# A change to a kernel

A Trainium2 kernel in raw Bass. Each change is traced through the code before it is run; then its result is given, and at the end why.

## The inputs

From the reference program:

~~~python
kernel_name = 'mk_flamingo_gated_d2_seqx_r8_975eb1'
~~~

The reference program's inputs, by name, type and shape:

~~~text
x: float32 [8, 128, 128]
ctx_1024: float32 [8, 128, 128]
g_xattn: float32 [2]
g_ffn: float32 [2]
L0_xattn_w_q: float32 [128, 128]
L0_xattn_b_q: float32 [128]
L0_xattn_w_k: float32 [128, 128]
L0_xattn_b_k: float32 [128]
L0_xattn_w_v: float32 [128, 128]
L0_xattn_b_v: float32 [128]
L0_xattn_w_o: float32 [128, 128]
L0_xattn_b_o: float32 [128]
L0_ffn_w_gate: float32 [512, 128]
L0_ffn_w_up: float32 [512, 128]
L0_ffn_w_down: float32 [128, 512]
L1_xattn_Wq: float32 [128, 128]
L1_xattn_bq: float32 [128]
L1_xattn_Wk: float32 [128, 128]
L1_xattn_bk: float32 [128]
L1_xattn_Wv: float32 [128, 128]
L1_xattn_bv: float32 [128]
L1_xattn_Wo: float32 [128, 128]
L1_xattn_bo: float32 [128]
L1_ffn_Wg: float32 [16, 128]
L1_ffn_We_gate: float32 [16, 64, 128]
L1_ffn_We_up: float32 [16, 64, 128]
L1_ffn_We_down: float32 [16, 128, 64]
L1_ffn_Ws_gate: float32 [256, 128]
L1_ffn_Ws_up: float32 [256, 128]
L1_ffn_Ws_down: float32 [128, 256]
L1_ffn_Wsg: float32 [1, 128]
~~~

## The kernel

This version passes the check below. Parts that the changes do not touch are left out, as marked.

~~~python
from contextlib import ExitStack
import numpy as np
import concourse.bass as bass
from concourse import mybir
F32 = mybir.dt.float32
BF16 = mybir.dt.bfloat16
ALU = mybir.AluOpType
ACT = mybir.ActivationFunctionType
AX = mybir.AxisListType
B, S, D = 8, 128, 128
# ... lines 11 to 18 stand in the diff
NE, HID, SHARED = 16, 64, 256
NR = NE + 1
NC = (NE * HID + SHARED) // 128
SCALE = float(DK) ** -0.5
EPS = 1e-5
# ... lines 24 to 33 stand in the diff
def build(nc, x, ctxT, aw, fw, lw, sel, ew, out):
    es = ExitStack()
    with es:
        def sb(name, shape, dt=F32):
            return es.enter_context(nc.sbuf_tensor(name, shape, dt))
        def sem(name):
            return es.enter_context(nc.semaphore(name))
        bank = [es.enter_context(nc.psum_tensor(f"bank{i}", [128, 512], F32)) for i in range(8)]
        x_all = sb("x_all", [128, B * D])
        cT = sb("cT", [128, B * S])
        a = sb("a", [128, A_COLS])
        ones_sq = sb("ones_sq", [128, 128])
        maskb = sb("maskb", [128, 128], BF16)
        identb = sb("identb", [128, 128], BF16)
        fws = sb("fws", [128, 3 * INNER])
        lws = sb("lws", [128, L_COLS])
        sels = sb("sels", [3 * NR, NC * 128], BF16)
        ews = sb("ews", [128, NC * 3 * 128 + NR])
        tg = sb("tg", [128, 4])
        stats = sb("stats", [128, B * 6])
        mv = sb("mv", [128, B * 2])
        ve = sb("ve", [128, B])
# ... lines 56 to 71 stand in the diff
        pT = sb("pT", [128, 2, W])
# ... lines 73 to 79 stand in the diff
        fmean = sb("fmean", [128, 3])
        fclip = sb("fclip", [128, 3])
        fscale = sb("fscale", [128, 3])
        fdown = sb("fdown", [128, 1])
        fq32 = sb("fq32", [128, 3 * INNER])
        fq = sb("fq", [128, 3, INNER], BF16)
# ... lines 86 to 91 left out
        f_xqT = sb("f_xqT", [128, B * S], BF16)
        f_sil = kxf[:, 2 * B * D:3 * B * D].rearrange("p (u n) -> p u n", u=2)
        f_h = kxf[:, 3 * B * D:4 * B * D].rearrange("p (u n) -> p u n", u=2)
        f_ah = sb("f_ah", [128, B, 4])
# ... lines 96 to 102 stand in the diff
        s3 = rest1[:, 2:4, :]
        p3, pT3 = sx[:, 0:2, :], sx[:, 2:4, :]
        pn3 = pr[:, 0:2, :]
        m3 = sb("m3", [128, 2, HALF * H])
        l3 = sb("l3", [128, 2, HALF * H])
        n4 = sb("n4", [128, 2, W])
        nT4 = sb("nT4", [128, 2, W])
# ... lines 110 to 120 left out
        whi = sb("whi", [128, B, 3, NR], BF16)
        wr1 = sb("wr1", [128, B, NR])
        wT = sb("wT", [3 * NR, B * S], BF16)
# ... lines 124 to 144 stand in the diff
            return bank[6 if n >= HALF else 6 + n % 2]
        XSTEPS = 4
# ... lines 147 to 154 stand in the diff
            for s in range(2):
                sp.wait_ge(sm["e_res"], s + 1)
                sp.dma_start(out[:, s * W:(s + 1) * W], x_all[:, s * W:(s + 1) * W]).then_inc(sm["stored"], 16)
            sp.wait_ge(sm["stored"], 32)
        @block.gpsimd
        def _(pool):
            nc.gpsimd.memset(identb[:, :], 0.0).then_inc(sm["ident_ok"], 1)
            nc.gpsimd.memset(maskb[:, :], 0.0).then_inc(sm["ident_ok"], 1)
            pool.wait_ge(sm["ident_ok"], 2)
            nc.gpsimd.affine_select(out=identb[:, :], in_=identb[:, :], compare_op=ALU.not_equal, fill=1.0,
                                    base=0, pattern=[[-1, 128]], channel_multiplier=1).then_inc(sm["ident_ok"], 1)
            nc.gpsimd.affine_select(out=maskb[:, :], in_=maskb[:, :], compare_op=ALU.is_ge, fill=MASKED,
                                    base=0, pattern=[[-1, 128]], channel_multiplier=1).then_inc(sm["ident_ok"], 1)
            nc.gpsimd.memset(ones_sq[:, :], 1.0).then_inc(sm["const_ok"], 1)
            nc.gpsimd.memset(mhalf[:, :], -0.5).then_inc(sm["const_ok"], 1)
            nc.gpsimd.memset(top2[:, :, :], 3e38).then_inc(sm["const_ok"], 1)
            pool.wait_ge(sm["const_ok"], 3)
            def rstd_of(r, s):
                hs = slice(s * HALF, (s + 1) * HALF)
                pool.wait_ge(sm[f"ln_mv{s}"], HALF * (r + 1))
                nc.gpsimd.tensor_scalar(ve[:, hs], mv[:, :].rearrange("p (b t) -> p b t", t=2)[:, hs, 1], EPS, None,
# ... lines 176 to 187 stand in the diff
                                    x_all[:, :].rearrange("p (b d) -> p b d", d=D),
                                    gbo[:, :].unsqueeze(1).to_broadcast([128, B, D]), ALU.add).then_inc(sm["x_bo"], 1)
            pool.wait_ge(sm["w_scale"], 1)
            for m in range(3):
                nc.gpsimd.tensor_scalar(fq32[:, bass.ts(m, INNER)], fws[:, bass.ts(m, INNER)], fscale[:, m:m + 1],
                                        MAGIC, ALU.mult, ALU.add).then_inc(sm["w_r32"], 1)
            for m in range(3):
                pool.wait_ge(sm["w_r32"], m + 1)
                nc.gpsimd.tensor_scalar(fq32[:, bass.ts(m, INNER)], fq32[:, bass.ts(m, INNER)], MAGIC, 1.0,
                                        ALU.subtract, ALU.min).then_inc(sm["w_clipd"], 1)
            for m in range(3):
# ... lines 199 to 204 stand in the diff
            for b in range(HALF, B):
                last = nc.gpsimd.tensor_scalar(tok(f_xn, b), tok(x_all, b), mv[:, 2 * b:2 * b + 1], rstd[:, b:b + 1],
                                               ALU.subtract, ALU.mult)
            last.then_inc(sm["f_xn1"], 1)
            pool.wait_ge(sm["gbo3_ok"], 1)
            def bias_into_x(s):
                pool.wait_ge(sm["n3r"], s + 1)
                xs = x_all[:, s * W:(s + 1) * W].rearrange("p (b d) -> p b d", d=D)
                nc.gpsimd.tensor_tensor(xs, xs, gbo3[:, :].unsqueeze(1).to_broadcast([128, HALF, D]),
                                        ALU.add).then_inc(sm["x_bo3"], 1)
            for s in range(2):
                rstd_of(2, s)
                bias_into_x(s)
                rstd_of(3, s)
# ... lines 219 to 265 stand in the diff
            def vo_copy(s):
                act.wait_ge(sm["vop"], s + 1)
# ... lines 268 to 281 stand in the diff
                    kq_copy(0)
                pT_copy(2)
                if not last:
                    exp(n + 1, 1)
# ... lines 286 to 305 stand in the diff
            attn(B - 1, False, True)
            def xqT_copy(s):
                act.wait_ge(sm["f_xqTp"], s + 1)
                nc.scalar.activation(f_xqT[:, s * W:(s + 1) * W], bank[5 * (1 - s)][:, :].bitcast(BF16)[:, 0:W],
                                     ACT.Copy).then_inc(sm["f_xqTs"], 1)
            def silu(n):
                u = n % 2
                act.wait_ge(sm["f_gp"], n + 1)
                nc.scalar.activation(f_sil[:, u, :], bank[1 + u][:, :], ACT.Silu,
                                     scale=f_deq[:, 0, bass.ds(n, 1)]).then_inc(sm["f_silr"], 1)
            def hidden_scale(n):
                u = n % 2
                act.wait_ge(sm["f_hstep"], STEPS2 * n + 3)
                nc.scalar.activation(f_ht[:, u, :], f_h[:, u, :], ACT.Identity,
                                     scale=f_ah[:, n, 2:3]).then_inc(sm["f_htr"], 1)
            def hT_copy(n):
                u = n % 2
                act.wait_ge(sm["f_hTp"], n + 1)
                nc.scalar.activation(f_hqT[:, u, :], bank[5][:, :].bitcast(BF16)[:, 0:INNER],
                                     ACT.Copy).then_inc(sm["f_hTs"], 1)
            def xT3_copy(s):
                act.wait_ge(sm["t3p"], s + 1)
                nc.scalar.activation(nT3[:, s, :], bank[7][:, :], ACT.Copy).then_inc(sm["t3s"], 1)
            def exp3(s):
                act.wait_ge(sm["s3r"], s + 1)
                nc.scalar.activation(p3[:, s, :], s3[:, s, :], ACT.Exp, scale=SCALE).then_inc(sm["p3r"], 1)
            def pT3_copy(s):
                act.wait_ge(sm["pt3p"], s + 1)
                nc.scalar.activation(pT3[:, s, :], bank[7][:, :], ACT.Copy).then_inc(sm["pt3s"], 1)
            def xT4_copy(s):
                act.wait_ge(sm["t4p"], s + 1)
                nc.scalar.activation(nT4[:, s, :], bank[5 + 2 * s][:, :], ACT.Copy).then_inc(sm["t4s"], 1)
            def logits_copy(s):
                act.wait_ge(sm["lgp"], s + 1)
                nc.scalar.activation(lg[:, s * HALF:(s + 1) * HALF, :],
                                     bank[5 + 2 * s][:, 0:HALF * NR].rearrange("p (b e) -> p b e", e=NR),
                                     ACT.Copy).then_inc(sm["lgs"], 1)
# ... lines 343 to 346 left out
            def wT_copy(s):
                act.wait_ge(sm["wTp"], s + 1)
                nc.scalar.activation(wT[:, s * W:(s + 1) * W], bank[5 + 2 * s][:, :].bitcast(BF16)[0:3 * NR, 0:W],
                                     ACT.Copy).then_inc(sm["wTs"], 1)
# ... lines 351 to 386 left out
            for k in range(2 * NC):
# ... lines 388 to 403 left out
                elif k == 9:
                    wT_copy(1)
        @block.vector
        def _(dve):
# ... lines 408 to 412 left out
            def wait_rstd(r, s):
                dve.wait_ge(sm[f"ln_mv{s}"], HALF * (r + 1))
                dve.wait_ge(sm[f"ln_rstd{s}"], r + 1)
# ... lines 416 to 423 stand in the diff
            def normalize_half(s):
                wait_rstd(0, s)
                for b in range(HALF):
                    last = normalize(xn[:, s, b * D:(b + 1) * D], HALF * s + b)
# ... lines 428 to 478 stand in the diff
                V.bn_stats(tok(stats, n, 6), tok(x_all, n)).then_inc(sm[f"ln_stats{s}"], 1)
            def attn(n, before, before2, half=0):
                def top(j):
                    dve.wait_ge(sm["a_S"], 4 * n + j + 1)
                    V.tensor_reduce(mx[:, j, :], bank[j][:, :].rearrange("p (h k) -> p h k", h=4), AX.X,
                                    ALU.max).then_inc(sm["a_mx"], 1)
                def sub(j):
                    dve.wait_ge(sm["a_mx"], 4 * n + j + 1)
                    if before:
                        dve.wait_ge(sm["a_exp"], 4 * n + j - 3)
                    V.tensor_tensor(sx[:, j, :].rearrange("p (h k) -> p h k", h=4),
                                    bank[j][:, :].rearrange("p (h k) -> p h k", h=4),
                                    mx[:, j, :].unsqueeze(2).to_broadcast([128, 4, S]),
                                    ALU.subtract).then_inc(sm["a_sub"], 1)
# ... lines 493 to 510 stand in the diff
                attn(n, True, True, 0)
            for n in range(HALF + 2, B):
                attn(n, True, True, 1)
            aggregate(1, 0)
            residual(B - 2)
            layer_stats(B - 2, 1)
            def x_normalize(s):
                wait_rstd(1, s)
                for b in range(s * HALF, (s + 1) * HALF):
                    last = normalize(f_xn[:, b * D:(b + 1) * D], b)
                last.then_inc(sm[f"f_xn{s}"], 1)
            def x_quantize(s):
                hs = slice(s * HALF, (s + 1) * HALF)
                at = lambda k: XSTEPS * s + k - 1
# ... lines 525 to 529 left out
                dve.wait_ge(sm["f_xstep"], at(2))
                V.tensor_scalar(f_a[:, 1, hs], f_a[:, 0, hs], QMIN, 1.0 / 127.0, ALU.max, ALU.mult)\
                    .then_inc(sm["f_xstep"], 1)
                dve.wait_ge(sm["f_xstep"], at(3))
                V.reciprocal(f_a[:, 2, hs], f_a[:, 1, hs]).then_inc(sm["f_xstep"], 1)
                V.tensor_scalar(f_deq[:, 0, hs], f_a[:, 1, hs], fclip[:, 0:1], None, ALU.mult).then_inc(sm["f_deqr"], 1)
                V.tensor_scalar(f_deq[:, 1, hs], f_a[:, 1, hs], fclip[:, 1:2], None, ALU.mult).then_inc(sm["f_deqr"], 1)
                dve.wait_ge(sm["f_xstep"], at(4))
                V.tensor_tensor(seqs(f_t), seqs(f_xn), f_a[:, 2, hs].unsqueeze(2).to_broadcast([128, HALF, D]),
                                ALU.mult).then_inc(sm["f_xstep"], 1)
                dve.wait_ge(sm["f_xstep"], at(5))
                V.tensor_scalar(cols(f_xq), cols(f_t), MAGIC, MAGIC, ALU.add, ALU.subtract).then_inc(sm["f_xqr"], 1)
# ... lines 542 to 544 left out
            def hidden_round(n):
                u = n % 2
                dve.wait_ge(sm["f_htr"], n + 1)
                V.tensor_scalar(f_hq[:, u, :], f_ht[:, u, :], MAGIC, MAGIC,
                                ALU.add, ALU.subtract).then_inc(sm["f_hqr"], 1)
            def ffn_residual(n):
                dve.wait_ge(sm["f_yp"], n + 1)
                V.scalar_tensor_tensor(tok(x_all, n), down_bank(n)[:, 0:D], f_ah[:, n, 3:4], tok(x_all, n),
                                       ALU.mult, ALU.add).then_inc(sm["f_res"], 1)
            def ffn_stats(n):
                dve.wait_ge(sm["f_res"], n + 1)
                V.bn_stats(tok(stats, n, 6), tok(x_all, n)).then_inc(sm[f"ln_stats{n // HALF}"], 1)
            def ffn(n, before, before2):
                u = n % 2
                at = lambda k: STEPS2 * n + k
                dve.wait_ge(sm["f_up"], n + 1)
                dve.wait_ge(sm["f_silr"], n + 1)
                V.scalar_tensor_tensor(f_h[:, u, :], bank[3 + u][:, :], f_deq[:, 1, bass.ds(n, 1)], f_sil[:, u, :],
                                       ALU.mult, ALU.mult).then_inc(sm["f_hr"], 1)
# ... lines 564 to 566 left out
                dve.wait_ge(sm["f_hstep"], at(1))
# ... lines 568 to 578 left out
            def layer1_normalize(r, dst, s, done):
                wait_rstd(r, s)
                for b in range(HALF):
                    last = normalize(dst[:, s, b * D:(b + 1) * D], HALF * s + b)
# ... lines 583 to 609 left out
                V.scalar_tensor_tensor(xs, bank[7][:, :], tg[:, 1:2], xs, ALU.mult, ALU.add).then_inc(sm["x3r"], 1)
# ... lines 611 to 698 left out
            for k in range(2 * NC):
# ... lines 700 to 702 left out
                V.tensor_tensor(e_t[:, u, :], e_sil[:, u, :], bank[2 + u][:, :], ALU.mult).then_inc(sm["e_tr"], 1)
# ... lines 704 to 707 left out
                V.tensor_tensor(e_h[:, u, :], e_t[:, u, :], bank[4 + u][:, :], ALU.mult).then_inc(sm["e_hr"], 1)
# ... lines 709 to 712 left out
                elif k == 4:
                    residual3(1)
                elif k == 5:
                    layer1_normalize(3, n4, 1, "n4r")
                elif k == 7:
                    router_pick(1)
                elif k == 8:
                    router_weights(1)
                if k == NC:
                    moe_residual(0)
            moe_residual(1)
# ... lines 724 to 769 stand in the diff
            def scores(n):
                for j in range(NB):
                    rows = slice(32 * j, 32 * j + 32)
                    mm(bank[j][:, :], qT[rows, n * S:(n + 1) * S], km[rows, n, :, :].rearrange("p v t -> p (v t)"),
# ... lines 774 to 782 stand in the diff
                last.then_inc(sm["vop"], 1)
# ... lines 784 to 840 stand in the diff
            attn(B - 1, False, True)
            def xq_transposes(s):
                pe.wait_ge(sm["f_xqr"], s + 1)
                for b in range(s * HALF, (s + 1) * HALF):
                    c = b - s * HALF
                    last = nc.tensor.transpose(bank[5 * (1 - s)][:, :].bitcast(BF16)[:, c * S:(c + 1) * S],
                                               f_xq[:, b * D:(b + 1) * D], identb[:, :])
                last.then_inc(sm["f_xqTp"], 1)
            pe.wait_ge(sm["a_Ts"], 4 * B)
            xq_transposes(0)
            def gate_up(n):
# ... lines 852 to 855 left out
                for m, done in enumerate(("f_gp", "f_up")):
                    mm(bank[1 + 2 * m + u][:, :], f_xqT[:, bass.ts(n, S)], fq[:, m, :],
                       start=True, stop=True).then_inc(sm[done], 1)
            def h_transposes(n):
# ... lines 860 to 863 left out
                for c in range(4):
                    last = nc.tensor.transpose(bank[5][:, :].bitcast(BF16)[:, c * S:(c + 1) * S],
                                               f_hq[:, u, c * 128:(c + 1) * 128], identb[:, :])
                last.then_inc(sm["f_hTp"], 1)
            def down(n):
# ... lines 869 to 874 left out
                for c in range(4):
                    last = mm(down_bank(n)[:, 0:D], f_hqT[:, u, c * S:(c + 1) * S], fq[:, 2, c * D:(c + 1) * D],
                              start=(c == 0), stop=(c == 3))
                last.then_inc(sm["f_yp"], 1)
            def each(s, f):
                for b in range(HALF):
                    last = f(b, slice(b * S, (b + 1) * S))
                return last
            def x3_transposes(s):
                pe.wait_ge(sm["n3r"], s + 1)
                each(s, lambda b, c: nc.tensor.transpose(bank[7][:, c], n3[:, s, c], ident)).then_inc(sm["t3p"], 1)
            def scores3_bias(s):
                if s == 1:
                    pe.wait_ge(sm["t3s"], 2)
                mm(bank[7 * s][:, :], lws[:, L_BQ:L_BQ + 128], kb[:, s, :], start=True, stop=False)
            def scores3(s):
                pe.wait_ge(sm["t3s"], s + 1)
                each(s, lambda b, c: mm(bank[7 * s][:, c], nT3[:, s, c], kq[:, s, c],
                                        start=False, stop=(b == HALF - 1))).then_inc(sm["s3p"], 1)
            def p3_transposes(s):
                pe.wait_ge(sm["pn3r"], s + 1)
                each(s, lambda b, c: nc.tensor.transpose(bank[7][:, c], pn3[:, s, c], ident)).then_inc(sm["pt3p"], 1)
            def y3_proj(s):
                pe.wait_ge(sm["pt3s"], s + 1)
                each(s, lambda b, c: mm(bank[7][:, c], pT3[:, s, c], vo[:, s, c],
                                        start=True, stop=True)).then_inc(sm["y3p"], 1)
# ... lines 901 to 933 left out
            def down_proj(k):
                s, c, u = k // NC, k % NC, k % 2
                pe.wait_ge(sm["e_hr"], k + 1)
                for b in range(HALF):
                    last = mm(bank[6 + s][:, b * D:(b + 1) * D], e_h[:, u, b * S:(b + 1) * S], expert(c)[2],
# ... lines 939 to 977 left out
            pe.wait_ge(sm["ld_e"], 16)
# ... lines 979 to 982 left out
            pe.wait_ge(sm["ld_s"], 16)
            spread_weights(0)
            for k in range(2 * NC):
# ... lines 986 to 994 left out
                elif k == 3:
                    y3_proj(1)
                elif k == 5:
                    x4_transposes(1)
                elif k == 6:
                    logits(1)
                elif k == 8:
                    w_transposes(1)
def kernel(**inputs):
    import concourse.bacc as bacc
    import ml_dtypes
# ... lines 1006 to 1011 stand in the diff
        return w.reshape(-1, 128, D).transpose(2, 0, 1)
    def down_chunks(w):
        return w.T.reshape(-1, 128, D).transpose(1, 0, 2)
    x = i["x"].transpose(1, 0, 2).reshape(S, B * D)
# ... lines 1016 to 1025 stand in the diff
    lw = np.concatenate([
        i["L1_xattn_Wq"], i["L1_xattn_Wk"].T, i["L1_xattn_Wv"].T, i["L1_xattn_Wo"].T, sees,
        all_rows(i["L1_xattn_bo"]), np.broadcast_to(i["L1_xattn_bq"].reshape(D, 1), (D, 128)),
        i["L1_xattn_bk"].reshape(D, 1), i["L1_xattn_bv"].reshape(D, 1)], axis=1)
    owner = np.minimum(np.arange(NC * 128) // HID, NE)
    sel = np.tile((np.arange(NR)[:, None] == owner[None, :]), (3, 1)).astype(ml_dtypes.bfloat16)
    gate = chunks(np.concatenate([i["L1_ffn_We_gate"].reshape(NE * HID, D), i["L1_ffn_Ws_gate"]]))
    up = chunks(np.concatenate([i["L1_ffn_We_up"].reshape(NE * HID, D), i["L1_ffn_Ws_up"]]))
    down = down_chunks(np.concatenate([i["L1_ffn_We_down"].transpose(1, 0, 2).reshape(D, NE * HID),
                                       i["L1_ffn_Ws_down"]], axis=1))
    ew = np.concatenate([np.stack([gate, up, down], axis=2).reshape(128, NC * 3 * 128),
                         i["L1_ffn_Wg"].T, i["L1_ffn_Wsg"].T], axis=1)
# ... lines 1038 to 1046 left out
~~~

## The check

Each version is built for the chip and then run in the instruction-level simulator with its race detector on. The run must end, and the outputs must be finite and agree with the reference within bounds. A version can fail by a data race, a semaphore race, a deadlock, NaN or inf, wrong values, a read of memory that it has not written, or a refusal by the build. The simulator fills memory that was never written with NaN and refuses most reads of bytes that still belong to an earlier tile.

## Change 1, to the kernel above

~~~diff
--- before.py
+++ after.py
@@ -11,8 +11,6 @@
 H, DK = 16, 8
 NB = 4
 HG = H // NB
-VH = 8 * 128
-DIAG = 128 + DK
 INNER = 512
 KEYS = 8
 HALF = 4
@@ -24,10 +22,11 @@
 QMIN = 1e-5
 MAGIC = 1.5 * 2.0 ** 23
 MASKED = -1e30
-A_WQ, A_WK, A_WV, A_WO, A_ID, A_BO, A_BV = (128 * k for k in range(7))
-A_BQ, A_BK, A_GX, A_GF = 896, 897, 898, 900
-A_MK = 902
-A_COLS = 906
+A_WQ, A_WK, A_ID = 0, 128, 256
+A_BQ, A_BK, A_GX, A_GF, A_MK = 384, 385, 386, 388, 390
+A_1 = 394
+A_WV, A_WO, A_BO, A_BV = (A_1 + 128 * k for k in range(4))
+A_COLS = A_1 + 512
 L_WQ, L_WK, L_WV, L_WO, L_SEES, L_BO, L_BQ = (128 * k for k in range(7))
 L_BK, L_BV = 896, 897
 L_COLS = 898
@@ -56,16 +55,18 @@
         mhalf = sb("mhalf", [128, B])
         rstd = sb("rstd", [128, B])
         ident = a[:, A_ID:A_ID + 128]
-        values = sb("values", [128, B * D])
-        vm = sb("vm", [128, VH + VH + 128])
+        vz = sb("vz", [128, B, NB, HG, 32])
+        ob = sb("ob", [128, NB, 32])
         W = HALF * 128
         xn = sb("xn", [128, 2, W])
         xnT = sb("xnT", [128, 2, W])
         full = sb("full", [128, 4, W])
         rest1 = sb("rest1", [128, 4, W])
         qT = sb("qT", [128, B * S])
+        kT = sb("kT", [128, B * S])
         km = sb("km", [128, B, HG, S])
-        kT = sb("kT", [128, B * S])
+        vraw = rest1[:, 0:2, :].rearrange("p u n -> p (u n)")
+        raw3 = full
         mx = sb("mx", [128, NB, 4])
         sx = sb("sx", [128, NB, W])
         pr = sb("pr", [128, NB, W])
@@ -73,7 +74,6 @@
         gbo = sb("gbo", [128, D])
         gbo3 = sb("gbo3", [128, D])
         table = sb("table", [128, 2])
-        lsum = sb("lsum", [128, S])
         rl = sb("rl", [128, S])
         oT = sb("oT", [128, S])
         fabs = sb("fabs", [128, 3])
@@ -96,7 +96,8 @@
         f_ht = kxf[:, 4 * B * D:5 * B * D].rearrange("p (u n) -> p u n", u=2)
         f_hq = sb("f_hq", [128, 2, INNER], BF16)
         f_hqT = sb("f_hqT", [128, 2, INNER], BF16)
-        kb, vb = xn, xnT
+        kb = sb("kb", [128, 2, W])
+        vb = sb("vb", [128, 2, W])
         kq = sb("kq", [128, 2, W])
         vo = sb("vo", [128, 2, W])
         n3, nT3 = full[:, 0:2, :], full[:, 2:4, :]
@@ -124,21 +125,29 @@
         e_sil = full[:, 0:2, :]
         e_t = xnT
         e_h = rest1[:, 0:2, :]
-        names = """ld_x ld_c0 ld_c1 ld_a ld_f ld_l ld_s ld_e stored ident_ok const_ok gates_ok v_proj v_ok
+        names = """ld_x0 ld_x1 ld_c0 ld_c1 ld_a1 ld_a2 ld_f ld_l ld_s ld_e stored ident_ok const_ok gates_ok v_proj v_raw v_ok vz_zero ob_zero ob_ok
             ln_stats0 ln_stats1 ln_mv0 ln_mv1 ln_ve0 ln_ve1 ln_rstd0 ln_rstd1
-            a_xn a_xT a_xTs k_proj q_proj q_ok k_ok km_ok
-            gbo_ok gbo3_ok x_bo x_bo3 vm_zero vm_ok a_vm a_S a_mx a_sub a_exp a_T a_Ts a_PV a_ls a_rl a_on a_y a_res
+            a_xn a_xT a_xTs k_proj k_ok q_proj q_ok km_ok raw_ok
+            gbo_ok gbo3_ok x_bo x_bo3 a_S a_mx a_sub a_exp a_T a_Ts a_PV a_rl a_on a_y a_res
             w_abs w_sum w_mean w_clip w_scale w_deq w_r32 w_clipd w_q
             f_xn0 f_xn1 f_xstep f_deqr f_xqr f_xqTp f_xqTs f_gp f_up f_silr f_hr f_hstep f_htr f_hqr
             f_hTp f_hTs f_yp f_res
-            k3p k3s v3p v3s kqp kqs vop vos n3r t3p t3s s3p m3r s3r p3r l3r r3r pn3r pt3p pt3s y3p x3r
+            k3s v3s kqp kqs vop vos n3r t3p t3s s3p m3r s3r p3r l3r r3r pn3r pt3p pt3s y3p x3r
             n4r t4p t4s lgp lgs r_top r_two r_rest r_chosen r_le r_ex r_exc r_den r_rden r_wt r_split wTp wTs
             e_Gp e_gp e_up e_silr e_tr e_hr e_yp e_res""".split()
         sm = {n: sem(n) for n in names}
         block = es.enter_context(nc.Block())
-        def diagonal(u, half):
-            at = u * VH + 64 * half
-            return vm[:, at:at + 8 * DIAG].rearrange("p (h e) -> p h e", e=DIAG)[:, :, 0:DK]
+        def values_of(b):
+            flat = vz[:, b, :, :, :].rearrange("p j v e -> p (j v e)")
+            return bass.AP(flat.tensor, flat.offset,
+                           [list(flat.ap[0]), [HG * 32 + DK, NB], [32, HG], [1, DK]])
+        def job(n, j):
+            return 4 * n + j + min(max(n - 1, 0), 4)
+        def tile_copies(i):
+            for n in range(1, 5):
+                if i == job(n, NB):
+                    return "raw_ok", n
+            return "a_Ts", i + 1 - sum(i > job(n, NB) for n in range(1, 5))
         def tok(t, n, w=128):
             return t[:, bass.ts(n, w)]
         def down_bank(n):
@@ -147,8 +156,9 @@
         STEPS2 = 4
         @block.sync
         def _(sp):
-            sp.dma_start(x_all[:, :], x).then_inc(sm["ld_x"], 16)
-            sp.dma_start(a[:, :], aw).then_inc(sm["ld_a"], 16)
+            sp.dma_start(x_all[:, 0:W], x[:, 0:W]).then_inc(sm["ld_x0"], 16)
+            sp.dma_start(a[:, 0:A_1], aw[:, 0:A_1]).then_inc(sm["ld_a1"], 16)
+            sp.dma_start(x_all[:, W:2 * W], x[:, W:2 * W]).then_inc(sm["ld_x1"], 16)
             sp.dma_start(fws[:, :], fw).then_inc(sm["ld_f"], 16)
             sp.wait_ge(sm["ld_f"], 16)
             sp.dma_start(ews[:, :], ew).then_inc(sm["ld_e"], 16)
@@ -176,12 +186,24 @@
                                         ALU.add).then_inc(sm[f"ln_ve{s}"], 1)
                 pool.wait_ge(sm[f"ln_ve{s}"], r + 1)
                 nc.gpsimd.tensor_tensor(rstd[:, hs], ve[:, hs], mhalf[:, hs], ALU.pow).then_inc(sm[f"ln_rstd{s}"], 1)
-            nc.gpsimd.memset(vm[:, :], 0.0).then_inc(sm["vm_zero"], 1)
+            nc.gpsimd.memset(vz[:, :, :, :, :], 0.0).then_inc(sm["vz_zero"], 1)
+            nc.gpsimd.memset(ob[:, :, :], 0.0).then_inc(sm["ob_zero"], 1)
             rstd_of(0, 0)
             rstd_of(0, 1)
-            pool.wait_ge(sm["vm_zero"], 1)
-            for u in range(2):
-                nc.gpsimd.memset(diagonal(u, 1 - u), 1.0).then_inc(sm["vm_ok"], 1)
+            pool.wait_ge(sm["ob_zero"], 1)
+            for j in range(NB):
+                nc.gpsimd.memset(ob[:, j, DK * j:DK * (j + 1)], 1.0).then_inc(sm["ob_ok"], 1)
+            def spread_values(s):
+                pool.wait_ge(sm["ld_a2"], 16)
+                pool.wait_ge(sm["vz_zero"], 1)
+                pool.wait_ge(sm["v_raw"], s + 1)
+                for b in range(HALF * s, HALF * (s + 1)):
+                    nc.gpsimd.tensor_tensor(values_of(b),
+                                            vraw[:, b * D:(b + 1) * D].rearrange("p (j v d) -> p j v d", j=NB, v=HG),
+                                            a[:, A_BV:A_BV + D].rearrange("p (j v d) -> p j v d", j=NB, v=HG),
+                                            ALU.add).then_inc(sm["v_ok"], 1)
+            spread_values(0)
+            spread_values(1)
             pool.wait_ge(sm["gbo_ok"], 1)
             pool.wait_ge(sm["a_xn"], 2)
             nc.gpsimd.tensor_tensor(x_all[:, :].rearrange("p (b d) -> p b d", d=D),
@@ -199,6 +221,14 @@
                 pool.wait_ge(sm["w_clipd"], m + 1)
                 nc.gpsimd.tensor_scalar(fq[:, m, :], fq32[:, bass.ts(m, INNER)], -1.0, None,
                                         ALU.max).then_inc(sm["w_q"], 1)
+            pool.wait_ge(sm["ld_l"], 16)
+            for i in range(4):
+                product, done, s = ((kb, "k3s"), (vb, "v3s"))[i % 2] + (i // 2,)
+                pool.wait_ge(sm["raw_ok"], i + 1)
+                nc.gpsimd.tensor_tensor(product[:, s, :].rearrange("p (b t) -> p b t", b=HALF),
+                                        raw3[:, i, :].rearrange("p (b t) -> p b t", b=HALF),
+                                        lws[:, L_SEES:L_SEES + S].unsqueeze(1).to_broadcast([128, HALF, S]),
+                                        ALU.mult).then_inc(sm[done], 1)
             rstd_of(1, 0)
             rstd_of(1, 1)
             pool.wait_ge(sm["ln_rstd1"], 2)
@@ -219,47 +249,46 @@
         @block.scalar
         def _(act):
             act.dma_start(cT[:, 0:W], ctxT[:, 0:W]).then_inc(sm["ld_c0"], 16)
+            act.dma_start(a[:, A_1:A_COLS], aw[:, A_1:A_COLS]).then_inc(sm["ld_a2"], 16)
             act.dma_start(cT[:, W:2 * W], ctxT[:, W:2 * W]).then_inc(sm["ld_c1"], 16)
             act.dma_start(lws[:, :], lw).then_inc(sm["ld_l"], 16)
             act.dma_start(sels[:, :], sel).then_inc(sm["ld_s"], 16)
-            act.wait_ge(sm["ld_a"], 16)
+            act.wait_ge(sm["ld_a1"], 16)
             nc.scalar.activation(tg[:, :], a[:, A_GX:A_GX + 4], ACT.Tanh).then_inc(sm["gates_ok"], 1)
-            act.wait_ge(sm["gates_ok"], 1)
-            nc.scalar.activation(gbo[:, :], a[:, A_BO:A_BO + D], ACT.Copy, scale=tg[:, 0:1]).then_inc(sm["gbo_ok"], 1)
             def k_copy(s):
                 act.wait_ge(sm["k_proj"], s + 1)
-                nc.scalar.activation(kT[:, s * W:(s + 1) * W], bank[2 * s][:, :], ACT.Identity,
+                nc.scalar.activation(kT[:, s * W:(s + 1) * W], bank[4 + 3 * s][:, :], ACT.Identity,
                                      bias=a[:, A_BK:A_BK + 1]).then_inc(sm["k_ok"], 1)
             def q_copy(s):
                 act.wait_ge(sm["q_proj"], s + 1)
-                nc.scalar.activation(qT[:, s * W:(s + 1) * W], bank[2 * s + 1][:, :], ACT.Identity,
+                nc.scalar.activation(qT[:, s * W:(s + 1) * W], bank[5][:, :], ACT.Identity,
                                      bias=a[:, A_BQ:A_BQ + 1]).then_inc(sm["q_ok"], 1)
+            def v_copy(s):
+                act.wait_ge(sm["v_proj"], s + 1)
+                nc.scalar.activation(vraw[:, s * W:(s + 1) * W], bank[4 + 3 * s][:, :],
+                                     ACT.Copy).then_inc(sm["v_raw"], 1)
             def xT_copy(s):
                 act.wait_ge(sm["a_xT"], s + 1)
-                nc.scalar.activation(xnT[:, s, :], bank[6 + s][:, :], ACT.Copy).then_inc(sm["a_xTs"], 1)
+                nc.scalar.activation(xnT[:, s, :], bank[6][:, :], ACT.Copy).then_inc(sm["a_xTs"], 1)
             k_copy(0)
             xT_copy(0)
             q_copy(0)
             k_copy(1)
             xT_copy(1)
+            v_copy(0)
             q_copy(1)
+            v_copy(1)
+            act.wait_ge(sm["gates_ok"], 1)
+            act.wait_ge(sm["ld_a2"], 16)
+            nc.scalar.activation(gbo[:, :], a[:, A_BO:A_BO + D], ACT.Copy, scale=tg[:, 0:1]).then_inc(sm["gbo_ok"], 1)
             act.wait_ge(sm["ld_l"], 16)
             nc.scalar.activation(gbo3[:, :], lws[:, L_BO:L_BO + D], ACT.Copy,
                                  scale=tg[:, 1:2]).then_inc(sm["gbo3_ok"], 1)
-            def sums_copy(n, u):
-                act.wait_ge(sm["a_PV"], 4 * n + 2 * u + 2)
-                nc.scalar.activation(lsum[64 * u:64 * u + 64, :], bank[6 + u][64 - 64 * u:128 - 64 * u, 0:S],
-                                     ACT.Copy).then_inc(sm["a_ls"], 1)
             def exp(n, j, first=False):
                 act.wait_ge(sm["a_sub"], 4 * n + j + 1)
                 if not first:
-                    act.wait_ge(sm["a_T"], 4 * n + j - 3)
+                    act.wait_ge(sm["a_T"], job(n - 1, j) + 1)
                 nc.scalar.activation(pr[:, j, :], sx[:, j, :], ACT.Exp, scale=SCALE).then_inc(sm["a_exp"], 1)
-            def masked_values(n, u, first=False):
-                if not first:
-                    act.wait_ge(sm["a_PV"], 4 * n - 2 + 2 * u)
-                nc.scalar.activation(diagonal(u, u), values[:, bass.ds(n * D + 64 * u, 64)]
-                                     .rearrange("p (h e) -> p h e", e=DK), ACT.Copy).then_inc(sm["a_vm"], 1)
             def kq_copy(s):
                 act.wait_ge(sm["kqp"], s + 1)
                 nc.scalar.activation(kq[:, s, :], bank[s][:, :], ACT.Copy).then_inc(sm["kqs"], 1)
@@ -268,14 +297,21 @@
                 nc.scalar.activation(vo[:, s, :], bank[2 + s][:, :], ACT.Copy).then_inc(sm["vos"], 1)
             def attn(n, first, last):
                 def pT_copy(j):
-                    act.wait_ge(sm["a_T"], 4 * n + j + 1)
+                    act.wait_ge(sm["a_T"], job(n, j) + 1)
                     if not first or j >= 2:
                         act.wait_ge(sm["a_PV"], 4 * n + j - 1)
-                    nc.scalar.activation(pT[:, j % 2, :], bank[4 + j % 2][:, :], ACT.Copy).then_inc(sm["a_Ts"], 1)
+                    nc.scalar.activation(pT[:, j % 2, :], bank[4 + job(n, j) % 2][:, :],
+                                         ACT.Copy).then_inc(sm["a_Ts"], 1)
+                def layer1_copy():
+                    i = n - 1
+                    act.wait_ge(sm["a_T"], job(n, NB) + 1)
+                    act.wait_ge(sm["ld_l"], 16)
+                    nc.scalar.activation(raw3[:, i, :], bank[4 + job(n, NB) % 2][:, :], ACT.Identity,
+                                         bias=lws[:, (L_BK, L_BV)[i % 2]:(L_BK, L_BV)[i % 2] + 1])\
+                        .then_inc(sm["raw_ok"], 1)
                 pT_copy(0)
                 exp(n, 3, first)
                 pT_copy(1)
-                masked_values(n, 1, first)
                 if not last:
                     exp(n + 1, 0)
                 if last:
@@ -286,20 +322,16 @@
                 else:
                     kq_copy(1)
                 pT_copy(3)
-                sums_copy(n, 0)
+                if 1 <= n <= 4:
+                    layer1_copy()
                 if not last:
-                    masked_values(n + 1, 0)
                     exp(n + 1, 2)
                 else:
                     nc.scalar.activation(table[:, 0:1], tg[:, 0:1], ACT.Silu)
                     vo_copy(0)
                     vo_copy(1)
-                sums_copy(n, 1)
             for j in range(3):
                 exp(0, j, True)
-            act.wait_ge(sm["v_ok"], 2)
-            act.wait_ge(sm["vm_ok"], 2)
-            masked_values(0, 0, True)
             attn(0, True, False)
             for n in range(1, B - 1):
                 attn(n, False, False)
@@ -416,8 +448,8 @@
             def normalize(dst, n):
                 return V.tensor_scalar(dst, tok(x_all, n), mv[:, bass.ds(2 * n, 1)], rstd[:, bass.ds(n, 1)],
                                        ALU.subtract, ALU.mult)
-            dve.wait_ge(sm["ld_x"], 16)
             for s in range(2):
+                dve.wait_ge(sm[f"ld_x{s}"], 16)
                 for b in range(s * HALF, (s + 1) * HALF):
                     V.bn_stats(stats[:, 6 * b:6 * b + 6], x_all[:, b * D:(b + 1) * D]).then_inc(sm[f"ln_stats{s}"], 1)
                 aggregate(0, s)
@@ -428,51 +460,34 @@
                 last.then_inc(sm["a_xn"], 1)
             def k_masked(s):
                 dve.wait_ge(sm["k_ok"], s + 1)
+                dve.wait_ge(sm["ld_a1"], 16)
                 for v in range(HG):
                     V.tensor_scalar(km[:, HALF * s:HALF * (s + 1), v, :],
                                     kT[:, s * W:(s + 1) * W].rearrange("p (b t) -> p b t", b=HALF),
                                     a[:, A_MK + v:A_MK + v + 1], None, ALU.mult).then_inc(sm["km_ok"], 1)
-            def layer1_masked(s):
-                for p, done, b, product, bias in (("k3p", "k3s", 6, kb, L_BK), ("v3p", "v3s", 4, vb, L_BV)):
-                    dve.wait_ge(sm[p], s + 1)
-                    V.scalar_tensor_tensor(product[:, s, :].rearrange("p (b t) -> p b t", b=HALF),
-                                           bank[b + s][:, :].rearrange("p (b t) -> p b t", b=HALF),
-                                           lws[:, bias:bias + 1],
-                                           lws[:, L_SEES:L_SEES + S].unsqueeze(1).to_broadcast([128, HALF, S]),
-                                           ALU.add, ALU.mult).then_inc(sm[done], 1)
             normalize_half(0)
             k_masked(0)
             normalize_half(1)
-            k_masked(1)
             dve.wait_ge(sm["ld_f"], 16)
             V.tensor_reduce(fabs[:, :], fws[:, :].rearrange("p (m n) -> p m n", m=3), AX.X, ALU.add,
                             apply_absolute_value=True).then_inc(sm["w_abs"], 1)
-            for s in range(2):
-                dve.wait_ge(sm["v_proj"], s + 1)
-                V.tensor_tensor(values[:, s * W:(s + 1) * W].rearrange("p (b d) -> p b d", d=D),
-                                bank[4 + s][:, :].rearrange("p (b d) -> p b d", d=D),
-                                a[:, A_BV:A_BV + D].unsqueeze(1).to_broadcast([128, HALF, D]),
-                                ALU.add).then_inc(sm["v_ok"], 1)
-            dve.wait_ge(sm["ld_l"], 16)
-            layer1_masked(0)
-            dve.wait_ge(sm["w_sum"], 1)
-            V.tensor_scalar(fmean[:, :], bank[0][:, 0:3], 1.0 / (INNER * D), None, ALU.mult).then_inc(sm["w_mean"], 1)
-            dve.wait_ge(sm["w_mean"], 1)
-            V.tensor_scalar(fclip[:, :], fmean[:, :], QMIN, None, ALU.max).then_inc(sm["w_clip"], 1)
-            dve.wait_ge(sm["w_clip"], 1)
-            V.reciprocal(fscale[:, :], fclip[:, :]).then_inc(sm["w_scale"], 1)
-            V.tensor_tensor(fdown[:, :], fclip[:, 2:3], tg[:, 2:3], ALU.mult).then_inc(sm["w_deq"], 1)
-            layer1_masked(1)
+            k_masked(1)
+            def weight_scales():
+                dve.wait_ge(sm["w_sum"], 1)
+                V.tensor_scalar(fmean[:, :], bank[7][:, 0:3], 1.0 / (INNER * D), None, ALU.mult).then_inc(sm["w_mean"], 1)
+                dve.wait_ge(sm["w_mean"], 1)
+                V.tensor_scalar(fclip[:, :], fmean[:, :], QMIN, None, ALU.max).then_inc(sm["w_clip"], 1)
+                dve.wait_ge(sm["w_clip"], 1)
+                V.reciprocal(fscale[:, :], fclip[:, :]).then_inc(sm["w_scale"], 1)
+                V.tensor_tensor(fdown[:, :], fclip[:, 2:3], tg[:, 2:3], ALU.mult).then_inc(sm["w_deq"], 1)
             def heads_out(n):
-                dve.wait_ge(sm["a_ls"], 2 * n + 2)
-                V.reciprocal(rl[:, :], lsum[:, :]).then_inc(sm["a_rl"], 1)
+                dve.wait_ge(sm["a_PV"], 4 * n + 4)
+                V.reciprocal(rl[:, :], bank[6 + n % 2][:, S:2 * S]).then_inc(sm["a_rl"], 1)
                 dve.wait_ge(sm["a_rl"], n + 1)
-                for u in range(2):
-                    V.tensor_tensor(oT[64 * u:64 * u + 64, :], bank[6 + u][64 * u:64 * u + 64, 0:S],
-                                    rl[64 * u:64 * u + 64, :], ALU.mult).then_inc(sm["a_on"], 1)
+                V.tensor_tensor(oT[:, :], bank[6 + n % 2][:, 0:S], rl[:, :], ALU.mult).then_inc(sm["a_on"], 1)
             def residual(n):
                 dve.wait_ge(sm["a_y"], n + 1)
-                V.scalar_tensor_tensor(tok(x_all, n), bank[7][:, S:2 * S], tg[:, 0:1], tok(x_all, n),
+                V.scalar_tensor_tensor(tok(x_all, n), bank[6 + n % 2][:, 2 * S:3 * S], tg[:, 0:1], tok(x_all, n),
                                        ALU.mult, ALU.add).then_inc(sm["a_res"], 1)
             def layer_stats(n, s):
                 dve.wait_ge(sm["a_res"], n + 1)
@@ -493,18 +508,20 @@
                 top(0)
                 sub(0)
                 top(1)
+                if before2:
+                    residual(n - 2)
                 sub(1)
                 top(2)
+                if before2:
+                    layer_stats(n - 2, half)
                 sub(2)
                 top(3)
                 sub(3)
-                if before2:
-                    residual(n - 2)
                 if before:
                     heads_out(n - 1)
-                if before2:
-                    layer_stats(n - 2, half)
-            dve.wait_ge(sm["x_bo"], 1)
+                if n == 0:
+                    weight_scales()
+                    dve.wait_ge(sm["x_bo"], 1)
             attn(0, False, False)
             attn(1, True, False)
             for n in range(2, HALF + 2):
@@ -724,46 +741,55 @@
         @block.tensor
         def _(pe):
             mm = nc.tensor.matmul
-            pe.wait_ge(sm["ld_a"], 16)
-            pe.wait_ge(sm["const_ok"], 3)
+            def free_tile_bank(i):
+                if i == 0:
+                    pe.wait_ge(sm["v_raw"], 1)
+                elif i == 1:
+                    pe.wait_ge(sm["q_ok"], 2)
+                else:
+                    pe.wait_ge(sm[tile_copies(i - 2)[0]], tile_copies(i - 2)[1])
+            pe.wait_ge(sm["ld_a1"], 16)
+            def x_transposes(s):
+                pe.wait_ge(sm["a_xn"], s + 1)
+                if s == 1:
+                    pe.wait_ge(sm["a_xTs"], 1)
+                for b in range(HALF):
+                    last = nc.tensor.transpose(bank[6][:, b * S:(b + 1) * S], xn[:, s, b * D:(b + 1) * D], ident)
+                last.then_inc(sm["a_xT"], 1)
             def q_proj(s):
-                pe.wait_ge(sm["a_xn"], s + 1)
-                for b in range(HALF):
-                    last = nc.tensor.transpose(bank[6 + s][:, b * S:(b + 1) * S], xn[:, s, b * D:(b + 1) * D], ident)
-                last.then_inc(sm["a_xT"], 1)
                 pe.wait_ge(sm["a_xTs"], s + 1)
-                mm(bank[2 * s + 1][:, :], a[:, A_WQ:A_WQ + D], xnT[:, s, :], start=True, stop=True)\
+                if s == 1:
+                    pe.wait_ge(sm["q_ok"], 1)
+                mm(bank[5][:, :], a[:, A_WQ:A_WQ + D], xnT[:, s, :], start=True, stop=True)\
                     .then_inc(sm["q_proj"], 1)
             def k_proj(s):
                 pe.wait_ge(sm[f"ld_c{s}"], 16)
-                mm(bank[2 * s][:, :], a[:, A_WK:A_WK + D], cT[:, s * W:(s + 1) * W], start=True, stop=True)\
+                mm(bank[4 + 3 * s][:, :], a[:, A_WK:A_WK + D], cT[:, s * W:(s + 1) * W], start=True, stop=True)\
                     .then_inc(sm["k_proj"], 1)
-            k_proj(0)
-            q_proj(0)
-            k_proj(1)
-            q_proj(1)
-            for s in range(2):
+            def v_proj(s):
+                pe.wait_ge(sm["ld_a2"], 16)
+                pe.wait_ge(sm["k_ok"], s + 1)
                 for b in range(HALF):
-                    last = mm(bank[4 + s][:, b * D:(b + 1) * D], cT[:, (HALF * s + b) * S:(HALF * s + b + 1) * S],
+                    last = mm(bank[4 + 3 * s][:, b * D:(b + 1) * D],
+                              cT[:, (HALF * s + b) * S:(HALF * s + b + 1) * S],
                               a[:, A_WV:A_WV + D], start=True, stop=True)
                 last.then_inc(sm["v_proj"], 1)
-            pe.wait_ge(sm["ld_l"], 16)
-            for s in range(2):
-                if s == 1:
-                    pe.wait_ge(sm["w_abs"], 1)
-                    pe.wait_ge(sm["k_ok"], 1)
-                    mm(bank[0][:, 0:3], ones_sq[:, :], fabs[:, :], start=True, stop=True).then_inc(sm["w_sum"], 1)
-                pe.wait_ge(sm["a_xTs"], s + 1)
-                mm(bank[6 + s][:, :], lws[:, L_WK:L_WK + D], cT[:, s * W:(s + 1) * W],
-                   start=True, stop=True).then_inc(sm["k3p"], 1)
-                pe.wait_ge(sm["v_ok"], s + 1)
-                mm(bank[4 + s][:, :], lws[:, L_WV:L_WV + D], cT[:, s * W:(s + 1) * W],
-                   start=True, stop=True).then_inc(sm["v3p"], 1)
+            def weight_sums():
+                pe.wait_ge(sm["const_ok"], 3)
+                pe.wait_ge(sm["w_abs"], 1)
+                pe.wait_ge(sm["v_raw"], 2)
+                mm(bank[7][:, 0:3], ones_sq[:, :], fabs[:, :], start=True, stop=True).then_inc(sm["w_sum"], 1)
+            def layer1_proj(i):
+                n, weights = i + 1, (L_WK, L_WV)[i % 2]
+                pe.wait_ge(sm["ld_l"], 16)
+                free_tile_bank(job(n, NB))
+                mm(bank[4 + job(n, NB) % 2][:, :], lws[:, weights:weights + D], cT[:, (i // 2) * W:(i // 2 + 1) * W],
+                   start=True, stop=True).then_inc(sm["a_T"], 1)
             def y_proj(n):
-                pe.wait_ge(sm["a_on"], 2 * n + 2)
-                mm(bank[7][:, S:2 * S], oT[:, :], a[:, A_WO:A_WO + D], start=True, stop=True).then_inc(sm["a_y"], 1)
-            def score_mask(n, j, first):
-                if not first:
+                pe.wait_ge(sm["a_on"], n + 1)
+                mm(bank[6 + n % 2][:, 2 * S:3 * S], oT[:, :], a[:, A_WO:A_WO + D], start=True, stop=True).then_inc(sm["a_y"], 1)
+            def score_mask(n, j):
+                if n:
                     pe.wait_ge(sm["a_sub"], 4 * n + j - 3)
                 mm(bank[j][:, :], identb[:, :], maskb[:, :].unsqueeze(1).to_broadcast([128, 4, S]),
                    start=True, stop=False)
@@ -774,9 +800,11 @@
                        start=False, stop=True).then_inc(sm["a_S"], 1)
             def keys_times_queries(s):
                 pe.wait_ge(sm["a_sub"], 4 * B - 3 + s)
+                pe.wait_ge(sm["k3s"], s + 1)
                 mm(bank[s][:, :], lws[:, L_WQ:L_WQ + D], kb[:, s, :], start=True, stop=True).then_inc(sm["kqp"], 1)
             def values_times_outputs(s):
                 pe.wait_ge(sm["a_sub"], 4 * B - 1 + s)
+                pe.wait_ge(sm["v3s"], s + 1)
                 for b in range(HALF):
                     last = mm(bank[2 + s][:, b * D:(b + 1) * D], vb[:, s, b * S:(b + 1) * S],
                               lws[:, L_WO:L_WO + D], start=True, stop=True)
@@ -784,57 +812,70 @@
             def attn(n, first, last_one):
                 def next_mask(j):
                     if not last_one:
-                        score_mask(n + 1, j, False)
-                        if j == NB - 1:
-                            scores(n + 1)
+                        score_mask(n + 1, j)
                     else:
                         (keys_times_queries, values_times_outputs)[j // 2](j % 2)
                 def transposes(j):
+                    i = job(n, j)
                     pe.wait_ge(sm["a_exp"], 4 * n + j + 1)
-                    if not first or j >= 2:
-                        pe.wait_ge(sm["a_Ts"], 4 * n + j - 1)
+                    free_tile_bank(i)
                     for g in range(4):
-                        last = nc.tensor.transpose(bank[4 + j % 2][:, g * S:(g + 1) * S],
+                        last = nc.tensor.transpose(bank[4 + i % 2][:, g * S:(g + 1) * S],
                                                    pr[:, j, g * S:(g + 1) * S], ident)
                     last.then_inc(sm["a_T"], 1)
                 def pv(j):
-                    u = j // 2
                     pe.wait_ge(sm["a_Ts"], 4 * n + j + 1)
-                    if j % 2 == 0:
-                        pe.wait_ge(sm["a_vm"], 2 * n + u + 1)
-                        if not first:
-                            if u == 0:
-                                pe.wait_ge(sm["a_on"], 2 * n - 1)
-                            else:
-                                pe.wait_ge(sm["a_res"], n)
-                    for g in range(4):
-                        h = 4 * j + g
-                        last = mm(bank[6 + u][:, 0:S], vm[:, h * 128:(h + 1) * 128], pT[:, j % 2, g * S:(g + 1) * S],
-                                  start=(h % 8 == 0), stop=(h % 8 == 7))
+                    if j == 0 and n >= 2:
+                        pe.wait_ge(sm["a_res"], n - 1)
+                    for g in range(HG):
+                        probs = pT[:, j % 2, g * S:(g + 1) * S]
+                        out_rows = slice(32 * g, 32 * g + 32)
+                        mm(bank[6 + n % 2][out_rows, 0:S], vz[:, n, j, g, :], probs,
+                           start=(j == 0), stop=(j == NB - 1), skip_group_check=True)
+                    for g in range(HG):
+                        probs = pT[:, j % 2, g * S:(g + 1) * S]
+                        out_rows = slice(32 * g, 32 * g + 32)
+                        last = mm(bank[6 + n % 2][out_rows, S:2 * S], ob[:, j, :], probs,
+                                  start=False, stop=(j == NB - 1), skip_group_check=True)
                     last.then_inc(sm["a_PV"], 1)
                 transposes(0)
                 next_mask(0)
                 transposes(1)
                 next_mask(1)
                 pv(0)
-                if not first:
-                    y_proj(n - 1)
                 transposes(2)
                 next_mask(2)
                 pv(1)
                 next_mask(3)
+                if not last_one:
+                    if n + 1 == HALF:
+                        pe.wait_ge(sm["q_ok"], 2)
+                        pe.wait_ge(sm["km_ok"], 2 * HG)
+                    scores(n + 1)
                 transposes(3)
                 pv(2)
+                if 1 <= n <= 4:
+                    layer1_proj(n - 1)
+                if not first:
+                    y_proj(n - 1)
                 pv(3)
+            k_proj(0)
+            x_transposes(0)
+            k_proj(1)
+            q_proj(0)
             pe.wait_ge(sm["ident_ok"], 4)
-            pe.wait_ge(sm["w_mean"], 1)
-            pe.wait_ge(sm["km_ok"], 2 * HG)
-            pe.wait_ge(sm["q_ok"], 2)
             for j in range(NB):
-                score_mask(0, j, True)
+                score_mask(0, j)
+            pe.wait_ge(sm["q_ok"], 1)
+            pe.wait_ge(sm["km_ok"], HG)
             scores(0)
-            pe.wait_ge(sm["k3s"], 2)
-            pe.wait_ge(sm["v3s"], 2)
+            x_transposes(1)
+            v_proj(0)
+            q_proj(1)
+            v_proj(1)
+            weight_sums()
+            pe.wait_ge(sm["v_ok"], B)
+            pe.wait_ge(sm["ob_ok"], NB)
             attn(0, True, False)
             for n in range(1, B - 1):
                 attn(n, False, False)
@@ -1006,6 +1047,8 @@
     from concourse.bass_utils import run_bass_kernel_spmd
     i = {k: np.asarray(v) for k, v in inputs.items()}
     f32 = np.float32
+    def out_rows(w):
+        return w.reshape(NB, HG, DK, D).transpose(1, 0, 2, 3).reshape(D, D)
     def all_rows(v):
         return np.broadcast_to(v.reshape(1, -1), (128, v.size))
     def chunks(w):
@@ -1016,10 +1059,11 @@
     ctxT = i["ctx_1024"].transpose(2, 0, 1).reshape(D, B * S)
     of_group = (np.arange(D)[:, None] // DK % HG == np.arange(HG)[None, :]).astype(f32)
     aw = np.concatenate([
-        i["L0_xattn_w_q"].T, i["L0_xattn_w_k"].T, i["L0_xattn_w_v"].T, i["L0_xattn_w_o"].T,
-        np.eye(128, dtype=f32), all_rows(i["L0_xattn_b_o"]), all_rows(i["L0_xattn_b_v"]),
+        i["L0_xattn_w_q"].T, i["L0_xattn_w_k"].T, np.eye(128, dtype=f32),
         i["L0_xattn_b_q"].reshape(D, 1), i["L0_xattn_b_k"].reshape(D, 1),
-        all_rows(i["g_xattn"]), all_rows(i["g_ffn"]), of_group], axis=1)
+        all_rows(i["g_xattn"]), all_rows(i["g_ffn"]), of_group,
+        i["L0_xattn_w_v"].T, out_rows(i["L0_xattn_w_o"].T),
+        all_rows(i["L0_xattn_b_o"]), all_rows(i["L0_xattn_b_v"])], axis=1)
     fw = np.concatenate([i["L0_ffn_w_gate"].T, i["L0_ffn_w_up"].T,
                          down_chunks(i["L0_ffn_w_down"]).reshape(128, INNER)], axis=1)
     sees = (np.arange(D)[:, None] // DK == np.arange(S)[None, :] % H).astype(f32)
~~~

### Trace

1. Hunks, in order.
 - Constants: `aw` columns repacked, split at `A_1 = 394`.
 - Buffers: `values`, `vm`, `lsum` go. `vz`, `ob`, `kb`, `vb` come. `kT` moves ahead of `km`. `vraw` aliases `rest1[:, 0:2]`, `raw3` aliases `full`.
 - Semaphores and helpers `values_of`, `job`, `tile_copies`.
 - Sync and scalar loads split into `ld_x0/x1`, `ld_a1/a2`.
 - Pool: zeroes `vz` and `ob`, writes ones, `spread_values`, layer-1 masked products.
 - Scalar: projection copies from banks 4, 5, 6, 7; `layer1_copy`; `sums_copy` and `masked_values` removed.
 - Vector: `weight_scales` moved, `heads_out` and `residual` on bank `6 + n % 2`.
 - Tensor: new prologue, column-tiled `pv`, `layer1_proj`.
 - Host: `out_rows` and the `aw` order.

2. Host layout. Weights take 0 and 128, `ident` 256; bq 384, bk 385, gates 386 to 389, masks 390 to 393, then Wv 394, Wo 522, bo 650, bv 778, end 906. The constants give the same numbers. `tg` reads 386:390, inside the first load. ACT waits `ld_a1` before it, DVE waits `ld_a1` in `k_masked`, PE waits `ld_a1` at its start and `ld_a2` in `v_proj`, Pool waits `ld_a2`.

3. Does `values_of` match the head order? The step for j is 4*32+8 = 136, for v 32, so head 4j+v lands at `vz[b, j, v, 8j:8j+8]`. The first element (j=0, v=0) is at 0, the last block (3, 3) at 408+96 = 504 to 511, inside 512. The `pv` output row is 32v+8j+d, and `out_rows` transposes (j, v, d) to (v, j, d). `ob[:, j, 8j:8j+8] = 1` puts that head's sum on the same rows. The index maths agrees.

4. Accumulation bits. For j=0 the four value matmuls write partitions 32g..32g+31 with start. The Trainium skill's PSUM page says a start clears the whole bank over the quadrants written, so all four quadrants are clear before any sum matmul. Sums at columns 128:256 with `start=False` therefore overwrite at j=0 and add at j=1..3. No later start touches this bank until `y_proj(n)`, which waits `a_on >= n+1`, after both regions were read. All `pv` matmuls use K=128, one row tile, with different column tiles. That is sound.

5. Output bank reuse. For n=2, `pv(0)` waits `a_res >= 1`, the residual of item 0 in bank 6; for n=7 it waits 6, item 5 in bank 7. Bank 6 at n=0: the x transposes were copied by `a_xTs` 2, waited by `q_proj(1)`. Bank 7 at n=1 held `weight_sums`, read by DVE for `fmean`, and `pv` has no wait for that. Is it ordered? `transposes(0)` of n=1 waits `a_exp >= 5`, that exp waits `a_sub >= 5`, and DVE issues that sub after `weight_scales`, where it waited `w_mean`. The chain closes it.

6. Prologue banks. Bank 4: `k_proj(0)`, `k_ok` 1, `v_proj(0)`, `v_raw` 1, then job 0 waits `v_raw` 1. Bank 5: `q_proj(0)`, `q_ok` 1, `q_proj(1)`, then job 1 waits `q_ok` 2. Bank 7: `k_ok` 2 before `v_proj(1)`, `v_raw` 2 before the sums. ACT copy order is k0, x0, q0, k1, x1, v0, q1, v1. PE order is k0, x0, k1, q0, scores 0, x1, v0, q1, v1. PE's `km_ok >= 4` needs only k0 and DVE's first half. No cycle appears.

7. Jobs. n=0: 0..3; n=1: 4..7 plus layer-1 8; n=2: 9..12, 13; n=4: 19..22, 23; n=7: 32..35. PE increments `a_T` in exactly that order. `tile_copies(9)` is `a_Ts` 9, the ninth copy, item 2 tile 0; `tile_copies(8)` is `raw_ok` 1. Job 10 therefore waits `raw_ok` 1 for bank 4. At n=7, tile 3 is in bank 5, and `xq_transposes(0)` on bank 5 follows `a_Ts >= 32`. Counts hold.

8. `pT` slots: the copy waits `a_PV >= 4n+j-1`, which is tile 4n+j-2, the slot's last reader. `pr`: exp waits `job(n-1, j)+1`, the old transpose. Both right.

9. Deadlock at a middle trip, n=3. PE `scores(4)` needs `a_sub` up to 16, DVE's `sub(3)` of item 3. DVE reaches it after `residual(1)`, which needs `a_y` 2 from PE's attn(2), and `a_exp` 12, exp(2, 3). PE `y_proj(2)` waits `a_on` 3; DVE `heads_out(2)` needs `a_PV` 12, already done. PE `pv(0)` waits `a_res` 2, given by `residual(1)`. ACT's `layer1_copy` waits job 18, issued by PE before `y_proj(2)`. Each wait is met by earlier work.

10. First and last trips. DVE's end of attn(0) waits `w_sum` and `x_bo`. PE issues the sums before attn(0), and Pool's add needs `gbo_ok` and `a_xn` 2 only. In attn(7), `keys_times_queries` waits `k3s`, from Pool products whose `raw_ok` 1..4 come in items 1 to 4; Pool's preceding chain needs only `w_scale`.

11. `oT` is overwritten by `heads_out(n)` in attn(n+1): does `y_proj(n-1)` still read it? `residual(n-1)`, earlier in that same attn, waited `a_y >= n`. Closed for n=1..6; the placement of the last item is in left-out lines.

12. Removed waits. ACT no longer waits `gates_ok` before the copies, while DVE reads `tg` for `fdown`. `w_sum` follows `v_raw` 2, whose copy is issued after the Tanh; the skill's PSUM page gives ScalarE's queue as strict FIFO, and counting on the last of a run, as in `last.then_inc(sm["a_xn"], 1)`, is the kernel's own pattern. This is the thinnest edge found.

13. Aliases. `vraw` is read before `v_ok` 8, which PE waits; `e_h` comes much later. `raw3` is consumed before `k3s`/`v3s` 2, waited by PE in attn(7), while `n3` is written after attn(7). `kb` and `vb` have their own bytes, so `e_t = xnT` cannot hit them. The definition of `kxf`, which spans 5*1024 columns, is left out; nothing printed ties it to the order of `km` and `kT`.

14. Legality and space. Pool touches SBUF only. `scores` is unchanged. Each VectorE operation has one PSUM input. Growth is about 11 KiB per partition, and the buffers that are printed stay clearly under 208 KiB.

15. The riskiest new access is `pv` of item 1 writing bank 7 after the weight sums; the `a_exp`/`a_sub` chain through `weight_scales` closes it. No fault was found, so a pass is forecast, with residual doubt on the unprinted `kxf` and the `tg` edge.

Verdict before the run: it passes the check (chance of passing: 82 in 100).

### Result

The version passed the check.

## Why change 1 passed

A near version failed with a data race:

~~~text
RaceCondition: Single-core race (core 0)
READ(kb) without proper synchronization with prior op WRITE(kb) which is Pool instruction #41, but this READ is only synchronized with Pool instructions through #31.
Prior Instruction I-128 :  PL TensorTensor wait:S[raw_ok]>=1 out=[dt.float32@kb_set:[[1024, 128], [1, 512]]] in=[dt.float32@full_set:[[2048, 128], [1, 512]], dt.float32@lws_set+512:[[898, 128], [0, 4], [1, 128]]] op=AluOpType.mult  update:S[k3s]++1
[cut]
~~~

From that version to this one:

~~~diff
--- before.py
+++ after.py
@@ -801,7 +801,9 @@
             def keys_times_queries(s):
                 pe.wait_ge(sm["a_sub"], 4 * B - 3 + s)
+                pe.wait_ge(sm["k3s"], s + 1)
                 mm(bank[s][:, :], lws[:, L_WQ:L_WQ + D], kb[:, s, :], start=True, stop=True).then_inc(sm["kqp"], 1)
             def values_times_outputs(s):
                 pe.wait_ge(sm["a_sub"], 4 * B - 1 + s)
+                pe.wait_ge(sm["v3s"], s + 1)
                 for b in range(HALF):
                     last = mm(bank[2 + s][:, b * D:(b + 1) * D], vb[:, s, b * S:(b + 1) * S],
~~~

The move that could most easily break is the layer-1 masking. In the old kernel, VectorE wrote `kb` and `vb` in `layer1_masked`. TensorE waited `pe.wait_ge(sm["k3s"], 2)` and the matching `v3s` before `attn(0, ...)`.

Now Pool makes the products behind `pool.wait_ge(sm["raw_ok"], i + 1)`, between items 1 and 4 at the earliest, and the early TensorE waits are gone. The wait on `a_sub` orders them behind VectorE's subtractions, which free the bank. It says nothing about Pool's product.

The two lines `pe.wait_ge(sm["k3s"], s + 1)` and `pe.wait_ge(sm["v3s"], s + 1)` supply that order. Pool writes k0, v0, k1, v1, so `s + 1` is the right count for each.

The near version lacks both lines. Its message names the `kb` write, Pool instruction #41 (I-128), with `raw_ok>=1` and an update of `k3s`. It says the read was ordered only through Pool #31. The reader is not named; it is likely the matmul in `keys_times_queries(0)`. A race on `vb` is not shown by that run.

The deciding rule comes from the message and the code: a read of what another engine wrote needs a wait that covers the writer's completion. The overview page also requires semaphores between engines.

On a chip. No chip run of this version is shown, and a pass in the simulator leaves that open.

The trace in hindsight. The forecast was right. Step 10 came nearest to the deciding place: it cites the `k3s` wait in `keys_times_queries`, but only to rule out a deadlock. No step asks what orders the reads of `kb` and `vb` behind Pool's writes.

Step 10 is false in "needs `gbo_ok` and `a_xn` 2 only": Pool first runs both `spread_values`, which wait `ld_a2`, `vz_zero` and `v_raw` 1 and 2. "needs only `w_scale`" is false too: the queue ahead also waits `v_raw`, `gbo_ok`, `a_xn`, `w_r32` and `w_clipd`, and the products wait `ld_l`. The conclusion survives.

Step 6 is too narrow in "needs only k0 and DVE's first half". VectorE runs the `bn_stats` loop and `aggregate(0, s)` for both halves, with waits on `ld_x0` and `ld_x1`, before `normalize_half(0)` and `k_masked(0)`, and `k_masked` also waits `ld_a1`. None of these needs a later TensorE step, so its finding of no cycle survives.

Steps 11 and 13 leave lines unprinted, the last item and `kxf`. The pass settles both, and the `tg` edge of step 12, for the simulator only.

To carry over. When a product moves to another engine and its consumer's early waits are dropped, check that each late reader runs behind a wait that covers the new writer's completion, and do not take a wait that frees the destination bank as ordering the operand.
